# A change to a kernel

A Trainium2 kernel in raw Bass. Each change is traced through the code before it is run; then its result is given, and at the end why.

## The inputs

From the reference program:

~~~python
kernel_name = 'mk_macaron_d1_jaxref_r8_bf0d4b'
_drawn_inputs = setup_inputs
def setup_inputs(seed: int=0):
    np.random.seed(seed)
    _w = jnp.asarray
    def _L0_attn_setup():
        import jax, jax.numpy as jnp
        import numpy as np
        DIM = 128
        HEADS = 16
        HEAD_DIM = 64
        WINDOW = 64
        key = jax.random.key(seed)
        ks = jax.random.split(key, 9)
        s = lambda fan_in: 1.0 / np.sqrt(fan_in)
        x = jax.random.normal(ks[0], (2, 256, DIM), dtype=jnp.float32)
        W1 = jax.random.uniform(ks[1], (DIM, DIM), jnp.float32, -s(DIM), s(DIM))
        b1 = jax.random.uniform(ks[2], (DIM,), jnp.float32, -s(DIM), s(DIM))
        W2 = jax.random.uniform(ks[3], (DIM, DIM), jnp.float32, -s(DIM), s(DIM))
        b2 = jax.random.uniform(ks[4], (DIM,), jnp.float32, -s(DIM), s(DIM))
        Wg = jax.random.uniform(ks[5], (3 * HEADS * HEAD_DIM, DIM), jnp.float32, -s(DIM), s(DIM))
        bg = jax.random.uniform(ks[6], (3 * HEADS * HEAD_DIM,), jnp.float32, -s(DIM), s(DIM))
        Wo = jax.random.uniform(ks[7], (DIM, HEADS * HEAD_DIM), jnp.float32, -s(HEADS * HEAD_DIM), s(HEADS * HEAD_DIM))
        bo = jax.random.uniform(ks[8], (DIM,), jnp.float32, -s(HEADS * HEAD_DIM), s(HEADS * HEAD_DIM))
        return {'x': x, 'W1': W1, 'b1': b1, 'W2': W2, 'b2': b2, 'Wg': Wg, 'bg': bg, 'Wo': Wo, 'bo': bo}
    _L0_attn_in = _L0_attn_setup()
    def _L0_ffn_setup():
        import jax, jax.numpy as jnp
        import numpy as np
        DIM = 128
        HIDDEN = 384
        SCALE = 1.0 / 127.0
        def _dequant(w_int, dtype):
            return w_int.astype(dtype) * jnp.asarray(SCALE, dtype)
        key = jax.random.key(seed)
        k_x, k_g, k_u, k_d = jax.random.split(key, 4)
        x = jax.random.normal(k_x, (4, 256, DIM), dtype=jnp.float32)
        w_gate = jax.random.randint(k_g, (HIDDEN, DIM), -127, 128, dtype=jnp.int32)
        w_up = jax.random.randint(k_u, (HIDDEN, DIM), -127, 128, dtype=jnp.int32)
        w_down = jax.random.randint(k_d, (DIM, HIDDEN), -127, 128, dtype=jnp.int32)
        return {'x': x, 'w_gate': w_gate, 'w_up': w_up, 'w_down': w_down}
    _L0_ffn_in = _L0_ffn_setup()
    _d = {'L0_attn_x': _L0_attn_in['x'], 'L0_attn_W1': _L0_attn_in['W1'], 'L0_attn_b1': _L0_attn_in['b1'], 'L0_attn_W2': _L0_attn_in['W2'], 'L0_attn_b2': _L0_attn_in['b2'], 'L0_attn_Wg': _L0_attn_in['Wg'], 'L0_attn_bg': _L0_attn_in['bg'], 'L0_attn_Wo': _L0_attn_in['Wo'], 'L0_attn_bo': _L0_attn_in['bo'], 'L0_ffn_w_gate': _L0_ffn_in['w_gate'], 'L0_ffn_w_up': _L0_ffn_in['w_up'], 'L0_ffn_w_down': _L0_ffn_in['w_down']}
    _x0 = _d['L0_attn_x']
    _d['L0_attn_x'] = jax.random.normal(jax.random.fold_in(jax.random.key(seed), 1), (4, 1024, 128), dtype=_x0.dtype)
    del _x0
    return _d
def setup_inputs(seed=0):
    import zlib
    import numpy as np
    out = dict(_drawn_inputs(seed))
    spreads = {}
    factors = {'L0_attn_W1': 8.0,
     'L0_attn_b1': 8.0,
     'L0_attn_W2': 8.0,
     'L0_attn_b2': 8.0,
     'L0_attn_Wg': 8.0,
     'L0_attn_bg': 8.0,
     'L0_attn_Wo': 8.0,
     'L0_attn_bo': 8.0}
    for name, (base, spread) in spreads.items():
        noise = np.random.default_rng([zlib.crc32(name.encode()), seed]).standard_normal(out[name].shape)
        drawn = base * np.exp(spread * noise) if base else spread * noise
        out[name] = jnp.asarray(drawn.astype(out[name].dtype))
    for name, factor in factors.items():
        out[name] = (out[name] * factor).astype(out[name].dtype)
    return out
~~~

## The kernel

This version passes the check below. Parts that the changes do not touch are left out, as marked.

~~~python
from contextlib import ExitStack
import concourse.bass as bass
from concourse import mybir
F32 = mybir.dt.float32
F32R = mybir.dt.float32r
BF16 = mybir.dt.bfloat16
I32 = mybir.dt.int32
ALU = mybir.AluOpType
ACT = mybir.ActivationFunctionType
AX = mybir.AxisListType
P = 128
BANK = 512
MASKED = -3.0e38
EPS = 1e-5
class Tally:
    def __init__(self, sem, events, step=1):
        self.sem, self.events, self.step = sem, list(events), step
        self.per_pass = len(self.events) * step
    def after(self, event, turn):
        return (turn + 1) * self.per_pass + (self.events.index(event) + 1) * self.step
    def before(self, event, turn):
        return turn * self.per_pass + (self.events.index(event) + 1) * self.step
def macaron(nc, x, w1t, b1, w2t, b2, wqkvt, bqk, bv, wot, bo, wgatet, wupt, wdownt, out):
    TOK, D = x.shape
    BATCH, N = 4, TOK // 4
    DH, WINDOW = 64, 64
    PAIRS = wot.shape[0] // P
    TURNS = BATCH * PAIRS
    HID = wgatet.shape[1]
    HB = HID // P
    FS = 1.0 / 127.0
    CH = 512
    CHUNKS = TOK // CH
    CT = CH // P
    assert D == P and N == 1024 and CH == BANK
    STEPS = N // P
# ... lines 37 to 40 left out
    T_LAG, PV_LAG = 3, 5
    HEADS = "AB"
    SCORE = (0, 2)
    TRANSPOSED = (4, 5)
    ATTEND = 6
    MISC = 7
    ATTEND_AT = {5: 0, 7: 1, 1: 2, 3: 3}
    OUTPUTS = {6: "o0", 0: "o1", 2: "o2", 4: "o3"}
    JOBS = {1: "v0", 2: "v1", 3: "k0", 4: "k1", 5: "q0", 6: "q1"}
    FIRST = (("k0", 4), ("k1", 5), ("q0", 6))
    JOB_ORDER = list(JOBS.values())
    T_BANK = {"ln1": 1, "ln2": 7}
    DOWN = 0
    WORK = 7
    def mask_pieces(c):
        lo, hi = at_step[c] * P + WINDOW, width[c]
        cuts = [lo] + [b for b in (BANK,) if lo < b < hi] + [hi]
        return [(a // BANK, a % BANK, a - lo, b - a) for a, b in zip(cuts, cuts[1:])]
    with ExitStack() as ctx:
        def sb(name, shape, dt=F32):
            return ctx.enter_context(nc.sbuf_tensor(name, shape, dt))
        def sem(name):
            return ctx.enter_context(nc.semaphore(name))
# ... lines 64 to 68 left out
        b1_sb = sb("b1_sb", [P, 1])
# ... lines 70 to 76 left out
        wff = sb("wff", [P, 2 * HB, P], F32R)
        wdn = sb("wdn", [P, HB, P])
        xres = sb("xres", [P, TOK // P * D])
        h_sb = sb("h_sb", [P, TOK])
        probs = {(c, h): sb(f"probs{c}{h}", [P, blocks[c] * P]) for c in range(STEPS) for h in range(2)}
        probst = [sb(f"probst{k}", [P, 2 * STEPS, 2 * P]) for k in range(2)]
        negmax = sb("negmax", [P, STEPS, 2])
        sums = sb("sums", [P, STEPS, 2])
        recips = sb("recips", [P, STEPS, 2])
        qt = [[sb(f"qt{r}{s}", [P, N], F32R) for s in range(2)] for r in range(2)]
        kt = [[sb(f"kt{r}{s}", [P, N], F32R) for s in range(2)] for r in range(2)]
        wq_sb = sb("wq_sb", [P, PAIRS * P])
        vs = [sb(f"vs{r}", [P, STEPS, P]) for r in range(2)]
        attn = sb("attn", [P, STEPS // 2, 2 * P])
        hslot = [sb(f"hslot{r}", [P, N]) for r in range(2)]
        wslot = [sb(f"wslot{r}", [P, 3, P]) for r in range(2)]
        bslot = [sb(f"bslot{r}", [P, 2]) for r in range(2)]
        LNS = ["ln1", "ln2"]
        xn = {"ln1": [sb(f"xn_ln1{k}", [P, CT, D]) for k in range(2)], "ln2": [sb("xn_ln2", [P, CT, D])]}
        stats = {ln: [sb(f"stats_{ln}{k}", [P, CT, 6]) for k in range(2)] for ln in LNS}
        mv = {ln: [sb(f"mv_{ln}{k}", [P, CT, 2]) for k in range(3)] for ln in LNS}
# ... lines 98 to 104 left out
        y1 = sb("y1", [P, CH])
        iload = sb("iload", [P, 3 * HID], I32)
        bvx = vs[0]
        banks = ctx.enter_context(nc.psum_tensor("banks", [P, 8, BANK], F32))
# ... lines 109 to 114 left out
        zeroed = sem("zeroed")
        bq_scaled = sem("bq_scaled")
        bvx_ready = sem("bvx_ready")
        bo_done = sem("bo_done")
        stored = sem("stored")
        idle = sem("idle")
        class Phase:
            pass
        def phase(name, lns):
            t = Phase()
            T = lambda n, ev, step=1: Tally(sem(f"{name}_{n}"), ev, step)
            t.stat = {ln: T(f"stat_{ln}", [f"{s}{k}" for s in "sa" for k in range(CT)]) for ln in lns}
            t.rstd = {ln: T(f"rstd_{ln}", ["e", "r"]) for ln in lns}
            t.norm = {ln: T(f"norm_{ln}", [f"n{k}" for k in range(CT)] if ln == "ln1" else ["n3"]) for ln in lns}
            t.tr = {ln: T(f"tr_{ln}", ["t"]) for ln in lns}
            t.copied = {ln: T(f"copied_{ln}", ["c"]) for ln in lns}
            t.xlo = T("xlo", ["l"])
            t.gu = T("gu", [f"g{j}" for j in range(HB)] + [f"u{j}" for j in range(HB)])
            t.silu = T("silu", [f"g{j}" for j in range(HB)])
            t.hid = T("hid", [f"h{j}" for j in range(HB)])
            t.down = T("down", ["d"])
            t.x1 = T("x1", ["x"])
            t.biased = T("biased", ["b"])
            t.m1 = T("m1", ["m"])
            t.y1 = T("y1", ["y"])
            t.m2 = T("m2", ["m"])
            t.h = T("h", ["h"])
            return t
        pa, pd = phase("a", LNS), phase("d", LNS[:1])
        T = lambda n, ev, step=1: Tally(sem(n), ev, step)
        by_head = [f"{c}{h}" for c in range(STEPS) for h in HEADS]
        scored = T("scored", by_head)
        maxed = T("maxed", by_head)
        exped = T("exped", by_head)
# ... lines 149 to 156 left out
        qk_high = T("qk_high", ["k0", "k1", "q0", "q1"])
        qk_done = T("qk_done", ["k0", "k1", "q0", "q1"])
        v_done = T("v_done", ["v0", "v1"])
        wo_done = T("wo_done", ["o0", "o1", "o2", "o3"])
        wo_added = T("wo_added", ["o0", "o1", "o2", "o3"])
# ... lines 162 to 175 left out
        def done(eng, tally, event, t):
            if t >= 0:
                eng.wait_ge(tally.sem, tally.after(event, t))
        def chunk(t):
            return slice(t * CH, (t + 1) * CH)
        def give_credits(eng, name):
            for t in credits[name]:
                eng.sem_inc(t.sem, t.per_pass)
        def half(h):
            return slice(DH * h, DH * h + DH)
        def back(i, c, lag):
            return (i, c - lag) if c >= lag else (i - 1, c - lag + STEPS)
        def two_back(i, c):
            p = c // 2
            return (p - 2, i) if p >= 2 else (p + 2, i - 1)
        def last_pair(i, p):
            return (p - 1, i) if p else (STEPS // 2 - 1, i - 1)
        def job_turn(job, i):
            return i + 1 if job[0] in "kq" else i - 1 if job in ("o1", "o2", "o3") else i
        def runs(job, carry, more):
            return more if job[0] in "kq" else carry or job not in ("o1", "o2", "o3")
        block = ctx.enter_context(nc.Block())
        @block.sync
        def _(sp):
# ... lines 200 to 216 left out
            def load_slots(n, r):
                h_at = sp.snap((n // PAIRS) * N) if not isinstance(n, int) else 0
                g_at = sp.snap(n % PAIRS) if not isinstance(n, int) else n
                if not isinstance(n, int):
                    sp.wait_ge(proj.sem, proj.after("v1", n - 2))
                    sp.wait_ge(qk_done.sem, qk_done.after("q1", n - 2))
                if not (isinstance(n, int) and n == 0):
                    sp.wait_ge(slots.sem, slots.after("b", n - 1))
                sp.dma_start(hslot[r][:], h_sb[:, bass.ds(h_at, N)]).then_inc(slots.sem, 16)
                sp.dma_start(wslot[r][:, 1:3, :].unsqueeze(2), w_src[:, 1:3, bass.ds(g_at, 1), :]).then_inc(slots.sem, 16)
                sp.dma_start(wslot[r][:, 0:1, :], wq_sb[:].rearrange("p (g n) -> p g n", n=P)[:, bass.ds(g_at, 1), :]).then_inc(slots.sem, 16)
                sp.dma_start(bslot[r][:].unsqueeze(1), bqk_sb[:, bass.ds(g_at, 1), :]).then_inc(slots.sem, 16)
            sp.wait_ge(bq_scaled, 2)
            sp.wait_ge(pa.h.sem, pa.h.after("h", N // CH - 1))
# ... lines 231 to 237 left out
            with sp.Fori(0, CHUNKS) as t:
                at = sp.snap(t * CT)
                sp.wait_ge(pd.x1.sem, pd.x1.after("x", t))
                sp.dma_start(out_dst[:, bass.ds(at, CT), :], resident[:, bass.ds(at, CT), :]).then_inc(stored, 16)
            sp.wait_ge(stored, 16 * CHUNKS)
        @block.gpsimd
        def _(pool):
# ... lines 245 to 256 left out
            def rstd_of(ph, ln, t):
                done(pool, ph.stat[ln], f"a{CT - 1}", t)
                done(pool, ph.norm[ln], "n3", t - 3)
                pool.sem_inc(idle, 1)
                nc.gpsimd.tensor_scalar(veps[ln][:], mv[ln][t % 3][:, :, 1], EPS, None, ALU.add).then_inc(ph.rstd[ln].sem, 1)
                done(pool, ph.rstd[ln], "e", t)
                nc.gpsimd.tensor_tensor(rstd[ln][t % 3][:], veps[ln][:], mhalf[:], ALU.pow).then_inc(ph.rstd[ln].sem, 1)
            def layernorm(ph, t):
                done(pool, ph.rstd["ln1"], "r", t)
                done(pool, ph.tr["ln1"], "t", t - 2)
                pool.sem_inc(idle, 1)
                for k in range(CT):
                    nc.gpsimd.tensor_scalar(xn["ln1"][t % 2][:, k, :], xres[:, t * CH + k * D:t * CH + (k + 1) * D], mv["ln1"][t % 3][:, k, 0:1],
                                            rstd["ln1"][t % 3][:, k:k + 1], ALU.subtract, ALU.mult).then_inc(ph.norm["ln1"].sem, 1)
            def add_bias(t):
                if t == 0:
                    pool.wait_ge(bo_done, 2)
                done(pool, pa.norm["ln2"], "n3", t)
                here = xres[:, chunk(t)].rearrange("p (k d) -> p k d", d=D)
                nc.gpsimd.tensor_tensor(here, here, bo_all[:].unsqueeze(1).to_broadcast([P, CT, P]), ALU.add).then_inc(pa.biased.sem, 1)
            def feed_forward(ph):
                for t in range(3):
                    rstd_of(ph, "ln1", t)
                    if t < 2:
                        layernorm(ph, t)
                if ph is pa:
                    for c in range(STEPS):
                        if width[c] < blocks[c] * P:
                            for h in range(2):
                                nc.gpsimd.memset(probs[c, h][:, width[c]:], 0.0).then_inc(zeroed, 1)
                for t in range(CHUNKS + 2):
                    if ph is pa and 0 <= t - 2 < CHUNKS:
                        rstd_of(pa, "ln2", t - 2)
                    if t + 2 < CHUNKS:
                        layernorm(ph, t + 2)
                    if ph is pa and 0 <= t - 2 < CHUNKS:
                        add_bias(t - 2)
                    if t + 3 < CHUNKS:
                        rstd_of(ph, "ln1", t + 3)
            feed_forward(pa)
            def normalise(c, i):
                pool.wait_ge(inverted.sem, inverted.after(c, i))
                pool.sem_inc(idle, 1)
                for h in range(2):
                    here = probs[c, h][:, 0:width[c]]
                    nc.gpsimd.tensor_scalar(here, here, recips[:, c, h:h + 1], None, ALU.mult).then_inc(normed.sem, 1)
# ... lines 303 to 307 left out
        def _(act):
            give_credits(act, "scalar")
            def queries_keys(name, n, r, bank=MISC):
                kind, j = name[0], int(name[1])
                act.wait_ge(proj.sem, proj.after(name, n))
                nc.scalar.activation((qt if kind == "q" else kt)[r][0][:, j * BANK:(j + 1) * BANK], banks[:, bank, :], ACT.Identity,
                                     bias=bslot[r][:, 0:1] if kind == "q" else bslot[r][:, 1:2]).then_inc(qk_high.sem, 1)
            def copy_transposed(ph, ln, t):
                done(act, ph.tr[ln], "t", t)
                if ln == "ln1":
                    done(act, ph.gu, f"u{HB - 1}", t - 2)
                    nc.scalar.activation(xth[t % 2][:, 0, :], banks[:, T_BANK[ln], :], ACT.Copy).then_inc(ph.copied[ln].sem, 1)
                else:
                    done(act, ph.m1, "m", t - 1)
                    nc.scalar.activation(x2t[:], banks[:, T_BANK[ln], :], ACT.Copy).then_inc(ph.copied[ln].sem, 1)
            def silus(ph, t):
                for j in range(HB):
                    done(act, ph.gu, f"g{j}", t)
                    done(act, ph.hid, f"h{j}", t - 1)
                    nc.scalar.activation(gated[:, j, :], banks[:, 1 + j, :], ACT.Silu, scale=FS).then_inc(ph.silu.sem, 1)
            def inner(t):
                done(act, pa.m1, "m", t)
                done(act, pa.m2, "m", t - 1)
                nc.scalar.activation(y1[:], banks[:, T_BANK["ln2"], :], ACT.Silu, bias=b1_sb[:]).then_inc(pa.y1.sem, 1)
            def hidden_state(t):
                done(act, pa.m2, "m", t)
                nc.scalar.activation(h_sb[:, chunk(t)], banks[:, T_BANK["ln2"], :], ACT.Identity, bias=b2_sb[:]).then_inc(pa.h.sem, 1)
            def feed_forward(ph):
                copy_transposed(ph, "ln1", 0)
                for t in range(CHUNKS + 3):
                    if t < CHUNKS:
                        silus(ph, t)
                    if ph is pa and t == 0:
                        act.wait_ge(bo_done, 1)
                        nc.scalar.activation(bo_all[:], banks[:, WORK, 0:P], ACT.Copy).then_inc(bo_done, 1)
                    if ph is pa and 0 <= t - 3 < CHUNKS:
                        hidden_state(t - 3)
                    if t + 1 < CHUNKS:
                        copy_transposed(ph, "ln1", t + 1)
                    if ph is pa and 0 <= t - 2 < CHUNKS:
                        copy_transposed(pa, "ln2", t - 2)
                        if t - 2 == CHUNKS - 1:
                            for name, bank in FIRST:
                                queries_keys(name, 0, 0, bank)
                        inner(t - 2)
            feed_forward(pa)
            def exps(c, i):
                act.wait_ge(turned.sem, turned.after((c, groups[c] - 1), i - 1))
                for h in range(2):
                    act.wait_ge(maxed.sem, maxed.after(f"{c}{HEADS[h]}", i))
                    src = banks[:, SCORE[h]:SCORE[h] + 2, :].rearrange("p b n -> p (b n)")[:, 0:width[c]]
                    nc.scalar.activation(probs[c, h][:, 0:width[c]], src, ACT.Exp, bias=negmax[:, c, h:h + 1],
                                         accum_out=sums[:, c, h:h + 1]).then_inc(exped.sem, 1)
            def take(c, g, i):
                act.wait_ge(turned.sem, turned.after((c, g), i))
                act.wait_ge(attended.sem, attended.after(*two_back(i, c)))
                w = min(4, 2 * blocks[c] - 4 * g)
                nc.scalar.activation(probst[c // 2 % 2][:, 4 * g:4 * g + w, c % 2 * P:(c % 2 + 1) * P],
                                     banks[:, TRANSPOSED[g % 2], 0:w * P].rearrange("p (t q) -> p t q", q=P), ACT.Copy).then_inc(taken[0].sem, 1)
            def attention_out(p, i):
                act.wait_ge(attended.sem, attended.after(p, i))
                act.wait_ge(wo_done.sem, wo_done.after(f"o{p}", i - 1))
                nc.scalar.activation(attn[:, p, :], banks[:, ATTEND, 0:2 * P], ACT.Copy).then_inc(attn_out.sem, 1)
            def step(c, i, r, carry=True, more=True):
                ti, tc = back(i, c, T_LAG)
                turning = carry or c >= T_LAG
                if turning:
                    take(tc, 0, ti)
                exps(c, i)
                if turning and groups[tc] > 2:
                    take(tc, 2, ti)
                if c in ATTEND_AT and (carry or c >= PV_LAG):
                    attention_out(ATTEND_AT[c], i if c >= PV_LAG else i - 1)
                job = JOBS.get(c, "none")
                if job[0] in "kq" and runs(job, carry, more):
                    queries_keys(job, job_turn(job, i), 1 - r if job_turn(job, 0) else r)
            queries_keys("q1", 0, 0, 4)
            for c in range(STEPS):
                step(c, 0, 0, carry=False)
            with act.Fori(0, TURNS // 2 - 1) as i2:
                for c in range(STEPS):
                    step(c, i2 * 2 + 1, 1)
                for c in range(STEPS):
                    step(c, i2 * 2 + 2, 0)
            for c in range(STEPS):
                step(c, TURNS - 1, 1, more=False)
            for c in range(PV_LAG):
                if c < T_LAG:
                    take(c + STEPS - T_LAG, 0, TURNS - 1)
                    if groups[c + STEPS - T_LAG] > 2:
                        take(c + STEPS - T_LAG, 2, TURNS - 1)
                if c in ATTEND_AT:
                    attention_out(ATTEND_AT[c], TURNS - 1)
            feed_forward(pd)
        @block.vector
        def _(dve):
            give_credits(dve, "vector")
            nc.vector.memset(ones_row[:], 1.0).then_inc(consts, 1)
            nc.vector.memset(bvx[:], 1.0).then_inc(consts, 1)
            dve.wait_ge(consts, 2)
            def statistics(ph, ln, t):
                done(dve, ph.norm[ln], "n3", t - 3)
                if ln == "ln2":
                    done(dve, ph.x1, "x", t)
                for k in range(CT):
                    nc.vector.bn_stats(stats[ln][t % 2][:, k, :], xres[:, t * CH + k * D:t * CH + (k + 1) * D]).then_inc(ph.stat[ln].sem, 1)
                done(dve, ph.stat[ln], f"s{CT - 1}", t)
                for k in range(CT):
                    nc.vector.bn_aggr(mv[ln][t % 3][:, k, :], stats[ln][t % 2][:, k, :]).then_inc(ph.stat[ln].sem, 1)
            def layernorm2(t):
                done(dve, pa.tr["ln2"], "t", t - 1)
                done(dve, pa.rstd["ln2"], "r", t)
                for k in range(CT):
                    last = nc.vector.tensor_scalar(xn["ln2"][0][:, k, :], xres[:, t * CH + k * D:t * CH + (k + 1) * D], mv["ln2"][t % 3][:, k, 0:1],
                                                   rstd["ln2"][t % 3][:, k:k + 1], ALU.subtract, ALU.mult)
                last.then_inc(pa.norm["ln2"].sem, 1)
            def low(ph, t):
                done(dve, ph.copied["ln1"], "c", t)
                done(dve, ph.gu, f"u{HB - 1}", t - 2)
                nc.vector.tensor_tensor(xth[t % 2][:, 1, :], banks[:, T_BANK["ln1"], :], xth[t % 2][:, 0, :], ALU.subtract).then_inc(ph.xlo.sem, 1)
            def gate(ph, t):
                for j in range(HB):
                    done(dve, ph.silu, f"g{j}", t)
                    done(dve, ph.gu, f"u{j}", t)
                    done(dve, ph.down, "d", t - 2)
                    nc.vector.tensor_tensor(hidden[t % 2][:, j, :], gated[:, j, :], banks[:, 1 + HB + j, :], ALU.mult).then_inc(ph.hid.sem, 1)
            def residual(ph, t):
                done(dve, ph.down, "d", t)
                here = xres[:, chunk(t)]
                nc.vector.scalar_tensor_tensor(out=here, in0=banks[:, DOWN, :], scalar=0.5 * FS * FS, in1=here,
                                               op0=ALU.mult, op1=ALU.add).then_inc(ph.x1.sem, 1)
            def feed_forward(ph):
                if ph is pa:
                    for t in range(3):
                        dve.wait_ge(x_loaded[t], 16)
                        statistics(ph, "ln1", t)
                        if t == 0:
                            dve.wait_ge(ints_loaded, 16 * 3)
                            nc.vector.tensor_copy(wff[:], iload[:, 0:2 * HID].rearrange("p (j n) -> p j n", n=P)).then_inc(weights_ready, 1)
                            nc.vector.tensor_copy(wdn[:], iload[:, 2 * HID:3 * HID].rearrange("p (j n) -> p j n", n=P)).then_inc(weights_ready, 1)
                low(ph, 0)
                if ph is pa:
                    dve.wait_ge(loaded, 16 * 9)
                    for g in range(PAIRS):
                        nc.vector.tensor_scalar(bvx[:, g, :], bvx[:, g, :], bv_sb[:, g:g + 1], None, ALU.mult).then_inc(bvx_ready, 1)
                    nc.vector.tensor_scalar(bqk_sb[:, :, 0], bqk_sb[:, :, 0], DH ** -0.5, None, ALU.mult).then_inc(bq_scaled, 1)
                    nc.vector.tensor_scalar(wq_sb[:], wq_sb[:], DH ** -0.5, None, ALU.mult).then_inc(bq_scaled, 1)
                for t in range(CHUNKS + 2):
                    if t < CHUNKS:
                        gate(ph, t)
                    if ph is pa and 0 <= t - 2 < CHUNKS:
                        layernorm2(t - 2)
                    if t + 1 < CHUNKS:
                        low(ph, t + 1)
                    if t + 3 < CHUNKS:
                        statistics(ph, "ln1", t + 3)
                    if 0 <= t - 1 < CHUNKS:
                        residual(ph, t - 1)
                        if ph is pa:
                            statistics(pa, "ln2", t - 1)
            feed_forward(pa)
            def row_max(c, i):
                for h in range(2):
                    dve.wait_ge(scored.sem, scored.after(f"{c}{HEADS[h]}", i))
                    src = banks[:, SCORE[h]:SCORE[h] + 2, :].rearrange("p b n -> p (b n)")[:, 0:width[c]]
                    nc.vector.tensor_reduce(negmax[:, c, h:h + 1], src, AX.X, ALU.max, negate=True).then_inc(maxed.sem, 1)
            def invert(c, i):
                dve.wait_ge(exped.sem, exped.after(f"{c}B", i))
                nc.vector.reciprocal(recips[:, c, :], sums[:, c, :]).then_inc(inverted.sem, 1)
            def take(c, g, i):
                dve.wait_ge(turned.sem, turned.after((c, g), i))
                dve.wait_ge(attended.sem, attended.after(*two_back(i, c)))
                w = min(4, 2 * blocks[c] - 4 * g)
                nc.vector.tensor_copy(probst[c // 2 % 2][:, 4 * g:4 * g + w, c % 2 * P:(c % 2 + 1) * P],
                                      banks[:, TRANSPOSED[g % 2], 0:w * P].rearrange("p (t q) -> p t q", q=P)).then_inc(taken[1].sem, 1)
            def queries_keys_low(name, n, r, bank=MISC):
                kind, j = name[0], int(name[1])
                dve.wait_ge(qk_high.sem, qk_high.after(name, n))
                high, low = (t[:, j * BANK:(j + 1) * BANK] for t in (qt if kind == "q" else kt)[r])
                nc.vector.scalar_tensor_tensor(out=low, in0=banks[:, bank, :], scalar=bslot[r][:, 0:1] if kind == "q" else bslot[r][:, 1:2],
                                               in1=high, op0=ALU.add, op1=ALU.subtract).then_inc(qk_done.sem, 1)
            def values(name, n, r):
                j = int(name[1])
                dve.wait_ge(proj.sem, proj.after(name, n))
                nc.vector.tensor_copy(vs[r][:, 4 * j:4 * j + 4, :].rearrange("p m d -> p (m d)"), banks[:, MISC, :]).then_inc(v_done.sem, 1)
            def add_output(name, i):
                j = int(name[1])
                first, second = at_step[2 * j:2 * j + 2]
                at = (i // PAIRS) * STEPS + first
                at = at if isinstance(at, int) else dve.snap(at)
                dve.wait_ge(wo_done.sem, wo_done.after(name, i))
                dve.wait_ge(wo_added.sem, wo_added.after(name, i - 1))
                here = xres[:].rearrange("p (k d) -> p k d", d=P)[:, bass.ds(at, 2, step=second - first), :]
                nc.vector.tensor_tensor(here, banks[:, ATTEND, 2 * P:4 * P].rearrange("p (k d) -> p k d", d=P), here, ALU.add).then_inc(wo_added.sem, 1)
            def evict(job, i, r, carry, more):
                if not runs(job, carry, more):
                    return
                if job[0] == "o":
                    if not carry:
                        done(dve, pa.biased, "b", CHUNKS - 1)
                    add_output(job, job_turn(job, i))
                elif job[0] == "v":
                    values(job, i, r)
                else:
                    queries_keys_low(job, job_turn(job, i), 1 - r if job_turn(job, 0) else r)
            def step(c, i, r, carry=True, more=True):
                ti, tc = back(i, c, T_LAG)
                turning = carry or c >= T_LAG
                row_max(c, i)
                if turning and groups[tc] > 1:
                    take(tc, 1, ti)
                job = JOBS.get(c, "none")
                if job[0] == "v":
                    evict(job, i, r, carry, more)
                if turning and groups[tc] > 3:
                    take(tc, 3, ti)
                invert(c, i)
                if c in OUTPUTS:
                    evict(OUTPUTS[c], i, r, carry, more)
                if job[0] in "kq":
                    evict(job, i, r, carry, more)
            for name, bank in FIRST:
                queries_keys_low(name, 0, 0, bank)
            queries_keys_low("q1", 0, 0, 4)
            for c in range(STEPS):
                step(c, 0, 0, carry=False)
            with dve.Fori(0, TURNS // 2 - 1) as i2:
                for c in range(STEPS):
                    step(c, i2 * 2 + 1, 1)
                for c in range(STEPS):
                    step(c, i2 * 2 + 2, 0)
            for c in range(STEPS):
                step(c, TURNS - 1, 1, more=False)
            for t in range(3):
                statistics(pd, "ln1", t)
            for c in range(PV_LAG):
                if c < T_LAG:
                    take(c + STEPS - T_LAG, 1, TURNS - 1)
                    if groups[c + STEPS - T_LAG] > 3:
                        take(c + STEPS - T_LAG, 3, TURNS - 1)
                if c in OUTPUTS:
                    add_output(OUTPUTS[c], TURNS - 1)
            dve.wait_ge(wo_added.sem, wo_added.after("o3", TURNS - 1))
            feed_forward(pd)
        @block.tensor
        def _(pe):
            give_credits(pe, "tensor")
            mm = nc.tensor.matmul
            def transposed(ph, ln, t):
                if ln == "ln1":
                    done(pe, ph.norm[ln], "n3", t)
                    done(pe, ph.silu, "g0", t - 1)
                    src = xn[ln][t % 2]
                else:
                    done(pe, ph.norm[ln], "n3", t)
                    done(pe, pa.h, "h", t - 1)
                    src = xn[ln][0]
                for k in range(CT):
                    last = nc.tensor.transpose(banks[:, T_BANK[ln], k * P:(k + 1) * P], src[:, k, :], ident[:])
                last.then_inc(ph.tr[ln].sem, 1)
            def gate_up(ph, t):
                done(pe, ph.xlo, "l", t)
                for j in range(2 * HB):
                    if j < HB:
                        done(pe, ph.silu, f"g{j}", t - 1)
                    else:
                        done(pe, ph.hid, f"h{j - HB}", t - 1)
                    mm(banks[:, 1 + j, :], wff[:, j, :], xth[t % 2][:, 0, :], start=True, stop=False)
                    mm(banks[:, 1 + j, :], wff[:, j, :], xth[t % 2][:, 1, :], start=False, stop=True).then_inc(ph.gu.sem, 1)
            def down(ph, t):
                done(pe, ph.hid, f"h{HB - 1}", t)
                done(pe, ph.x1, "x", t - 1)
                for k in range(CT):
                    for j in range(HB):
                        last = mm(banks[:, DOWN, k * P:(k + 1) * P], hidden[t % 2][:, j, k * P:(k + 1) * P], wdn[:, j, :],
                                  start=(j == 0), stop=(j == HB - 1))
                    if k == 1 and ph is pa and 0 <= t - 1 < CHUNKS:
                        transposed(pa, "ln2", t - 1)
                last.then_inc(ph.down.sem, 1)
            def inner(t):
                done(pe, pa.copied["ln2"], "c", t)
                mm(banks[:, T_BANK["ln2"], :], w1_sb[:], x2t[:], start=True, stop=True).then_inc(pa.m1.sem, 1)
            def outer(t):
                done(pe, pa.y1, "y", t)
                mm(banks[:, T_BANK["ln2"], :], w2_sb[:], y1[:], start=True, stop=True).then_inc(pa.m2.sem, 1)
            def project(name, n, r, bank=MISC):
                kind, j = name[0], int(name[1])
                if name == "k0":
                    pe.wait_ge(slots.sem, slots.after("b", n))
                w = wslot[r][:, "qkv".index(kind), :]
                bank = banks[:, bank, :]
                if kind != "v":
                    last = mm(bank, w, hslot[r][:, j * BANK:(j + 1) * BANK], start=True, stop=True)
                else:
                    for m in range(4):
                        toks = slice((4 * j + m) * P, (4 * j + m + 1) * P)
                        last = mm(bank[:, m * P:(m + 1) * P], hslot[r][:, toks], w, start=True, stop=True)
                last.then_inc(proj.sem, 1)
            def feed_forward(ph):
                transposed(ph, "ln1", 0)
                if ph is pa:
                    pe.wait_ge(weights_ready, 2)
                for t in range(CHUNKS + 3):
                    if t < CHUNKS:
                        gate_up(ph, t)
                    if ph is pa and t == 0:
                        pe.wait_ge(loaded, 16 * 9)
                        pe.wait_ge(consts, 2)
                        pe.wait_ge(bvx_ready, PAIRS)
                        for g in range(PAIRS):
                            mm(banks[:, WORK, 0:P], bvx[:, g, :], wo_sb[:, g, :], start=(g == 0), stop=False)
                        mm(banks[:, WORK, 0:P], ones_row[:], bo_row[:], start=False, stop=True).then_inc(bo_done, 1)
                    if ph is pa and t == 2:
                        pe.wait_ge(bo_done, 2)
                    if ph is pa and 0 <= t - 3 < CHUNKS:
                        outer(t - 3)
                    if t + 1 < CHUNKS:
                        transposed(ph, "ln1", t + 1)
                    if 0 <= t - 1 < CHUNKS:
                        down(ph, t - 1)
                    elif ph is pa and 0 <= t - 2 < CHUNKS:
                        transposed(pa, "ln2", t - 2)
                        for name, bank in FIRST:
                            project(name, 0, 0, bank)
                    if ph is pa and 0 <= t - 2 < CHUNKS:
                        inner(t - 2)
            pe.wait_ge(gp_const, 6)
            feed_forward(pa)
            def misc_read(job, n):
                if job[0] in "kq":
                    pe.wait_ge(qk_done.sem, qk_done.after(job, n))
                else:
                    pe.wait_ge(v_done.sem, v_done.after(job, n))
            def output(name, i):
                j = int(name[1])
                g_at = (i % PAIRS) * P
                g_at = g_at if isinstance(g_at, int) else pe.snap(g_at)
                pe.wait_ge(attn_out.sem, attn_out.after(j, i))
                w = wo_sb[:].rearrange("p g n -> p (g n)")[:, bass.ds(g_at, P)]
                for b in range(2):
                    last = mm(banks[:, ATTEND, (2 + b) * P:(3 + b) * P], attn[:, j, b * P:(b + 1) * P], w, start=True, stop=True)
                last.then_inc(wo_done.sem, 1)
            def masks(c, i):
                pe.wait_ge(exped.sem, exped.after(*(lambda t, s: (f"{s}B", t))(*back(i, c, 1))))
                for h in range(2):
                    for b, col, m0, w in mask_pieces(c):
                        mm(banks[:, SCORE[h] + b, col:col + w], ident16[:], mask16[:, m0:m0 + w], start=True, stop=False, skip_group_check=True)
            def score(c, i, r):
                masked = {b for b, _, _, _ in mask_pieces(c)}
                if c < 2:
                    pe.wait_ge(qk_done.sem, qk_done.after(("q0", "q1")[c], i))
                edges = list(range(0, width[c], BANK)) + [width[c]]
                for b, (a, z) in enumerate(zip(edges, edges[1:])):
# ... lines 661 to 682 left out
            def attend(p, i, r):
                if p == 0:
                    pe.wait_ge(v_done.sem, v_done.after("v1", i))
                pe.wait_ge(attn_out.sem, attn_out.after(*last_pair(i, p)))
                q, t = last_pair(i, p)
                pe.wait_ge(wo_added.sem, wo_added.after(f"o{q}", t))
                c0, c1 = 2 * p, 2 * p + 1
                for e in range(2):
                    pe.wait_ge(taken[e].sem, taken[e].after((c1, max(k for k in range(groups[c1]) if k % 2 == e)), i))
                for kb in range(blocks[c1]):
                    q = slice(0 if kb < blocks[c0] else P, 2 * P)
                    for h in range(2):
                        last = mm(banks[half(h), ATTEND, q], vs[r][:, kb, half(h)], probst[p % 2][:, 2 * kb + h, q],
                                  start=(kb == 0), stop=(kb == blocks[c1] - 1), skip_group_check=True)
                last.then_inc(attended.sem, 1)
            def turns_of(c, i, gs):
                for g in gs:
                    if g < groups[c]:
                        turn(c, g, i)
            def step(c, i, r, carry=True, more=True, final=False):
                ti, tc = back(i, c, T_LAG)
                turning = carry or c >= T_LAG
                attending = c in ATTEND_AT and (carry or c >= PV_LAG)
                score(c, i, r)
                if turning:
                    turns_of(tc, ti, (0, 1))
                job = JOBS.get(c, "none")
                if c in JOBS and runs(job, carry, more):
                    k = JOB_ORDER.index(job)
                    name, t = (JOB_ORDER[k - 1], i) if k else (JOB_ORDER[-1], i - 1)
                    misc_read(name, job_turn(name, t))
                    project(job, job_turn(job, i), 1 - r if job_turn(job, 0) else r)
                if attending:
                    attend(ATTEND_AT[c], *((i, r) if c >= PV_LAG else (i - 1, 1 - r)))
                if c in OUTPUTS and runs(OUTPUTS[c], carry, more):
                    output(OUTPUTS[c], job_turn(OUTPUTS[c], i))
                if turning:
                    turns_of(tc, ti, (2, 3))
                if not (final and c == STEPS - 1):
                    n, s = (i, c + 1) if c + 1 < STEPS else (i + 1, 0)
                    masks(s, n)
            pe.wait_ge(pa.h.sem, pa.h.after("h", CHUNKS - 1))
            pe.wait_ge(pa.x1.sem, pa.x1.after("x", CHUNKS - 1))
            pe.wait_ge(zeroed, 2 * sum(width[c] < blocks[c] * P for c in range(STEPS)))
            pe.wait_ge(qk_done.sem, qk_done.after("k0", 0))
            project("q1", 0, 0, 4)
            masks(0, 0)
            for c in range(STEPS):
                step(c, 0, 0, carry=False)
            with pe.Fori(0, TURNS // 2 - 1) as i2:
                for c in range(STEPS):
                    step(c, i2 * 2 + 1, 1)
                for c in range(STEPS):
                    step(c, i2 * 2 + 2, 0)
            for c in range(STEPS):
                step(c, TURNS - 1, 1, more=False, final=True)
            for c in range(PV_LAG):
                if c < T_LAG:
                    turns_of(c + STEPS - T_LAG, TURNS - 1, (0, 1, 2, 3))
                if c in ATTEND_AT:
                    attend(ATTEND_AT[c], TURNS - 1, 1)
                if c in OUTPUTS:
                    output(OUTPUTS[c], TURNS - 1)
            pe.wait_ge(wo_added.sem, wo_added.after("o3", TURNS - 1))
            feed_forward(pd)
def kernel(L0_attn_x, L0_attn_W1, L0_attn_b1, L0_attn_W2, L0_attn_b2, L0_attn_Wg, L0_attn_bg, L0_attn_Wo, L0_attn_bo,
           L0_ffn_w_gate, L0_ffn_w_up, L0_ffn_w_down):
    import numpy as np
    import concourse.bacc as bacc
    from concourse.bass_utils import run_bass_kernel_spmd
    x = np.asarray(L0_attn_x)
    bg = np.asarray(L0_attn_bg).reshape(3, -1, P)
    arrays = {
        "x": x.reshape(-1, x.shape[-1]),
        "w1t": np.asarray(L0_attn_W1).T, "b1": np.asarray(L0_attn_b1).reshape(-1, 1),
        "w2t": np.asarray(L0_attn_W2).T, "b2": np.asarray(L0_attn_b2).reshape(-1, 1),
        "wqkvt": np.asarray(L0_attn_Wg).T,
        "bqk": bg[0:2].transpose(2, 1, 0).reshape(P, -1), "bv": bg[2].T,
        "wot": np.asarray(L0_attn_Wo).T, "bo": np.asarray(L0_attn_bo).reshape(1, -1),
        "wgatet": np.asarray(L0_ffn_w_gate).T, "wupt": np.asarray(L0_ffn_w_up).T, "wdownt": np.asarray(L0_ffn_w_down).T,
    }
    nc = bacc.Bacc("TRN2", target_bir_lowering=False, num_devices=1)
    feed, args = {}, []
    for name, a in arrays.items():
        feed[f"in_{name}"] = np.ascontiguousarray(a)
        args.append(nc.dram_tensor(f"in_{name}", a.shape, mybir.dt.from_np(a.dtype), kind="ExternalInput").ap())
    out = nc.dram_tensor("y", arrays["x"].shape, F32, kind="ExternalOutput").ap()
    macaron(nc, *args, out)
    r = run_bass_kernel_spmd(nc, [feed], core_ids=[0])
    return r.results[0]["y"].reshape(x.shape)
~~~

## The check

Each version is built for the chip and then run in the instruction-level simulator with its race detector on. The run must end, and the outputs must be finite and agree with the reference within bounds. A version can fail by a data race, a semaphore race, a deadlock, NaN or inf, wrong values, a read of memory that it has not written, or a refusal by the build. The simulator fills memory that was never written with NaN and refuses most reads of bytes that still belong to an earlier tile.

## Change 1, to the kernel above

~~~diff
--- before.py
+++ after.py
@@ -47,7 +47,7 @@
     ATTEND_AT = {5: 0, 7: 1, 1: 2, 3: 3}
     OUTPUTS = {6: "o0", 0: "o1", 2: "o2", 4: "o3"}
     JOBS = {1: "v0", 2: "v1", 3: "k0", 4: "k1", 5: "q0", 6: "q1"}
-    FIRST = (("k0", 4), ("k1", 5), ("q0", 6))
+    FIRST = {"k0": 4, "k1": 5, "q0": 6, "q1": 3}
     JOB_ORDER = list(JOBS.values())
     T_BANK = {"ln1": 1, "ln2": 7}
     DOWN = 0
@@ -118,6 +118,7 @@
         bo_done = sem("bo_done")
         stored = sem("stored")
         idle = sem("idle")
+        table = sem("table")
         class Phase:
             pass
         def phase(name, lns):
@@ -333,7 +334,8 @@
                 done(act, pa.m2, "m", t)
                 nc.scalar.activation(h_sb[:, chunk(t)], banks[:, T_BANK["ln2"], :], ACT.Identity, bias=b2_sb[:]).then_inc(pa.h.sem, 1)
             def feed_forward(ph):
-                copy_transposed(ph, "ln1", 0)
+                if ph is pa:
+                    copy_transposed(ph, "ln1", 0)
                 for t in range(CHUNKS + 3):
                     if t < CHUNKS:
                         silus(ph, t)
@@ -345,11 +347,19 @@
                     if t + 1 < CHUNKS:
                         copy_transposed(ph, "ln1", t + 1)
                     if ph is pa and 0 <= t - 2 < CHUNKS:
+                        if t - 2 == CHUNKS - 1:
+                            queries_keys("q0", 0, 0, FIRST["q0"])
                         copy_transposed(pa, "ln2", t - 2)
+                        if t - 2 == CHUNKS - 2:
+                            queries_keys("k0", 0, 0, FIRST["k0"])
                         if t - 2 == CHUNKS - 1:
-                            for name, bank in FIRST:
-                                queries_keys(name, 0, 0, bank)
+                            queries_keys("q1", 0, 0, FIRST["q1"])
                         inner(t - 2)
+                        if t - 2 == CHUNKS - 2:
+                            queries_keys("k1", 0, 0, FIRST["k1"])
+                        if t - 2 == CHUNKS - 1:
+                            act.wait_ge(pa.y1.sem, pa.y1.after("y", t - 2))
+                            nc.scalar.activation(negmax[:, 0, 0:1], b1_sb[:], ACT.Exp, scale=0.0).then_inc(table, 1)
             feed_forward(pa)
             def exps(c, i):
                 act.wait_ge(turned.sem, turned.after((c, groups[c] - 1), i - 1))
@@ -381,7 +391,6 @@
                 job = JOBS.get(c, "none")
                 if job[0] in "kq" and runs(job, carry, more):
                     queries_keys(job, job_turn(job, i), 1 - r if job_turn(job, 0) else r)
-            queries_keys("q1", 0, 0, 4)
             for c in range(STEPS):
                 step(c, 0, 0, carry=False)
             with act.Fori(0, TURNS // 2 - 1) as i2:
@@ -396,6 +405,8 @@
                     take(c + STEPS - T_LAG, 0, TURNS - 1)
                     if groups[c + STEPS - T_LAG] > 2:
                         take(c + STEPS - T_LAG, 2, TURNS - 1)
+                if c == 2:
+                    copy_transposed(pd, "ln1", 0)
                 if c in ATTEND_AT:
                     attention_out(ATTEND_AT[c], TURNS - 1)
             feed_forward(pd)
@@ -436,6 +447,12 @@
                 here = xres[:, chunk(t)]
                 nc.vector.scalar_tensor_tensor(out=here, in0=banks[:, DOWN, :], scalar=0.5 * FS * FS, in1=here,
                                                op0=ALU.mult, op1=ALU.add).then_inc(ph.x1.sem, 1)
+            def queries_keys_low(name, n, r, bank=MISC):
+                kind, j = name[0], int(name[1])
+                dve.wait_ge(qk_high.sem, qk_high.after(name, n))
+                high, low = (t[:, j * BANK:(j + 1) * BANK] for t in (qt if kind == "q" else kt)[r])
+                nc.vector.scalar_tensor_tensor(out=low, in0=banks[:, bank, :], scalar=bslot[r][:, 0:1] if kind == "q" else bslot[r][:, 1:2],
+                                               in1=high, op0=ALU.add, op1=ALU.subtract).then_inc(qk_done.sem, 1)
             def feed_forward(ph):
                 if ph is pa:
                     for t in range(3):
@@ -445,8 +462,8 @@
                             dve.wait_ge(ints_loaded, 16 * 3)
                             nc.vector.tensor_copy(wff[:], iload[:, 0:2 * HID].rearrange("p (j n) -> p j n", n=P)).then_inc(weights_ready, 1)
                             nc.vector.tensor_copy(wdn[:], iload[:, 2 * HID:3 * HID].rearrange("p (j n) -> p j n", n=P)).then_inc(weights_ready, 1)
-                low(ph, 0)
                 if ph is pa:
+                    low(ph, 0)
                     dve.wait_ge(loaded, 16 * 9)
                     for g in range(PAIRS):
                         nc.vector.tensor_scalar(bvx[:, g, :], bvx[:, g, :], bv_sb[:, g:g + 1], None, ALU.mult).then_inc(bvx_ready, 1)
@@ -465,6 +482,9 @@
                         residual(ph, t - 1)
                         if ph is pa:
                             statistics(pa, "ln2", t - 1)
+                        if ph is pa and t == CHUNKS:
+                            queries_keys_low("k0", 0, 0, FIRST["k0"])
+                            queries_keys_low("k1", 0, 0, FIRST["k1"])
             feed_forward(pa)
             def row_max(c, i):
                 for h in range(2):
@@ -480,12 +500,6 @@
                 w = min(4, 2 * blocks[c] - 4 * g)
                 nc.vector.tensor_copy(probst[c // 2 % 2][:, 4 * g:4 * g + w, c % 2 * P:(c % 2 + 1) * P],
                                       banks[:, TRANSPOSED[g % 2], 0:w * P].rearrange("p (t q) -> p t q", q=P)).then_inc(taken[1].sem, 1)
-            def queries_keys_low(name, n, r, bank=MISC):
-                kind, j = name[0], int(name[1])
-                dve.wait_ge(qk_high.sem, qk_high.after(name, n))
-                high, low = (t[:, j * BANK:(j + 1) * BANK] for t in (qt if kind == "q" else kt)[r])
-                nc.vector.scalar_tensor_tensor(out=low, in0=banks[:, bank, :], scalar=bslot[r][:, 0:1] if kind == "q" else bslot[r][:, 1:2],
-                                               in1=high, op0=ALU.add, op1=ALU.subtract).then_inc(qk_done.sem, 1)
             def values(name, n, r):
                 j = int(name[1])
                 dve.wait_ge(proj.sem, proj.after(name, n))
@@ -526,9 +540,8 @@
                     evict(OUTPUTS[c], i, r, carry, more)
                 if job[0] in "kq":
                     evict(job, i, r, carry, more)
-            for name, bank in FIRST:
-                queries_keys_low(name, 0, 0, bank)
-            queries_keys_low("q1", 0, 0, 4)
+            queries_keys_low("q0", 0, 0, FIRST["q0"])
+            queries_keys_low("q1", 0, 0, FIRST["q1"])
             for c in range(STEPS):
                 step(c, 0, 0, carry=False)
             with dve.Fori(0, TURNS // 2 - 1) as i2:
@@ -545,6 +558,8 @@
                     take(c + STEPS - T_LAG, 1, TURNS - 1)
                     if groups[c + STEPS - T_LAG] > 3:
                         take(c + STEPS - T_LAG, 3, TURNS - 1)
+                if c == 3:
+                    low(pd, 0)
                 if c in OUTPUTS:
                     add_output(OUTPUTS[c], TURNS - 1)
             dve.wait_ge(wo_added.sem, wo_added.after("o3", TURNS - 1))
@@ -572,6 +587,8 @@
                         done(pe, ph.silu, f"g{j}", t - 1)
                     else:
                         done(pe, ph.hid, f"h{j - HB}", t - 1)
+                    if ph is pd and t == 0 and 1 + j == ATTEND:
+                        pe.wait_ge(wo_added.sem, wo_added.after("o3", TURNS - 1))
                     mm(banks[:, 1 + j, :], wff[:, j, :], xth[t % 2][:, 0, :], start=True, stop=False)
                     mm(banks[:, 1 + j, :], wff[:, j, :], xth[t % 2][:, 1, :], start=False, stop=True).then_inc(ph.gu.sem, 1)
             def down(ph, t):
@@ -604,8 +621,8 @@
                         last = mm(bank[:, m * P:(m + 1) * P], hslot[r][:, toks], w, start=True, stop=True)
                 last.then_inc(proj.sem, 1)
             def feed_forward(ph):
-                transposed(ph, "ln1", 0)
                 if ph is pa:
+                    transposed(ph, "ln1", 0)
                     pe.wait_ge(weights_ready, 2)
                 for t in range(CHUNKS + 3):
                     if t < CHUNKS:
@@ -625,12 +642,16 @@
                         transposed(ph, "ln1", t + 1)
                     if 0 <= t - 1 < CHUNKS:
                         down(ph, t - 1)
+                        if ph is pa and t == CHUNKS:
+                            project("k0", 0, 0, FIRST["k0"])
                     elif ph is pa and 0 <= t - 2 < CHUNKS:
+                        project("q0", 0, 0, FIRST["q0"])
                         transposed(pa, "ln2", t - 2)
-                        for name, bank in FIRST:
-                            project(name, 0, 0, bank)
+                        project("q1", 0, 0, FIRST["q1"])
                     if ph is pa and 0 <= t - 2 < CHUNKS:
                         inner(t - 2)
+                    if ph is pa and t == CHUNKS:
+                        project("k1", 0, 0, FIRST["k1"])
             pe.wait_ge(gp_const, 6)
             feed_forward(pa)
             def misc_read(job, n):
@@ -711,6 +732,8 @@
                     k = JOB_ORDER.index(job)
                     name, t = (JOB_ORDER[k - 1], i) if k else (JOB_ORDER[-1], i - 1)
                     misc_read(name, job_turn(name, t))
+                    if not carry and k == 0:
+                        done(pe, pa.h, "h", CHUNKS - 1)
                     project(job, job_turn(job, i), 1 - r if job_turn(job, 0) else r)
                 if attending:
                     attend(ATTEND_AT[c], *((i, r) if c >= PV_LAG else (i - 1, 1 - r)))
@@ -721,11 +744,8 @@
                 if not (final and c == STEPS - 1):
                     n, s = (i, c + 1) if c + 1 < STEPS else (i + 1, 0)
                     masks(s, n)
-            pe.wait_ge(pa.h.sem, pa.h.after("h", CHUNKS - 1))
             pe.wait_ge(pa.x1.sem, pa.x1.after("x", CHUNKS - 1))
             pe.wait_ge(zeroed, 2 * sum(width[c] < blocks[c] * P for c in range(STEPS)))
-            pe.wait_ge(qk_done.sem, qk_done.after("k0", 0))
-            project("q1", 0, 0, 4)
             masks(0, 0)
             for c in range(STEPS):
                 step(c, 0, 0, carry=False)
@@ -743,7 +763,9 @@
                     attend(ATTEND_AT[c], TURNS - 1, 1)
                 if c in OUTPUTS:
                     output(OUTPUTS[c], TURNS - 1)
-            pe.wait_ge(wo_added.sem, wo_added.after("o3", TURNS - 1))
+                if c == 2:
+                    pe.wait_ge(exped.sem, exped.after(f"{STEPS - 1}B", TURNS - 1))
+                    transposed(pd, "ln1", 0)
             feed_forward(pd)
 def kernel(L0_attn_x, L0_attn_W1, L0_attn_b1, L0_attn_W2, L0_attn_b2, L0_attn_Wg, L0_attn_bg, L0_attn_Wo, L0_attn_bo,
            L0_ffn_w_gate, L0_ffn_w_up, L0_ffn_w_down):
~~~

### Trace

1. The diff, hunk by hunk.
 - `FIRST` becomes a dict and adds q1 on bank 3.
 - New semaphore `table`.
 - ACT `feed_forward`: `copy_transposed("ln1", 0)` runs there only for pa. The k0, k1, q0 and q1 copies are spread over t=8 and t=9. A new Exp writes `negmax[:, 0, 0:1]` and increments `table`.
 - ACT: the q1 copy before step 0 is removed. The tail gains `copy_transposed(pd, "ln1", 0)` at c==2.
 - DVE: `queries_keys_low` moves up. `low(ph, 0)` runs there only for pa. k0 and k1 lows run at t=8, q0 and q1 lows before the steps, and `low(pd, 0)` at tail c==3.
 - PE `gate_up`: a wait on `wo_added` o3 before bank 6 of pd, t=0.
 - PE `feed_forward`: projections k0 (bank 4) and k1 (bank 5) at t=8, q0 (bank 6) and q1 (bank 3) at t=9.
 - PE: the `pa.h` wait for h 7 leaves the head of the attention and reappears before the first v0. The `qk_done` k0 wait goes with the old q1 projection.
 - PE tail: at c==2 it waits on `exped` and runs `transposed(pd, "ln1", 0)`. The `wo_added` wait before pd is removed.

2. Sizes: TOK=4096, CHUNKS=8, HB=3, PAIRS=8, TURNS=32. Gate banks are 1 to 3, up banks 4 to 6, down is 0, ln2 work is 7.

3. Are the projection banks free? At PE t=8, `down(7)` begins with `done(pe, ph.hid, "h2", 7)`. DVE's h2 follows h0 and h1 and waits for silu g2, so banks 3 to 6 have been read for chunk 7. No later `gate_up` exists in pa. The projections follow `down(7)`, and that wait closes this.

4. Event order. PE issues k0, k1, q0, q1; ACT copies k0, k1, q0, q1; DVE lows go k0, k1, q0, q1. This matches `qk_high` and `qk_done`. The list of `proj` is left out, but the issue order is the old one.

5. Can t=8 or t=9 cycle?
 - PE t=8: outer(5), down(7) holding transposed ln2 6, k0, inner(6), k1. ACT t=8: hidden_state(5), copy ln2 6, k0, inner(6), k1. Each ACT wait meets a PE item whose own ACT dependence is earlier.
 - DVE t=8: layernorm2(6), residual(7), ln2 statistics 7, then lows k0 and k1. Nothing PE or ACT does up to k1 needs DVE's t=9.
 - PE t=9: outer(6), q0, transposed ln2 7, q1, inner(7). ACT t=9: hidden_state(6), q0, copy 7, q1, inner(7). `transposed` needs h 6, `inner` needs copy 7; both come earlier on ACT. No cycle.

6. The removed `pa.h` 7 wait. One protected reader is `hidden_state(7)` on bank 7. The first attention write of bank 7 is v0 at c==1, and `if not carry and k == 0: done(pe, pa.h, "h", CHUNKS - 1)` precedes it. Bank 7 is closed. The wait also held all of the first scores behind ACT's stream up to `hidden_state(7)`. That is followed next.

7. The new Exp. ACT at t=9 ends with `inner(7)`, `act.wait_ge(pa.y1.sem, pa.y1.after("y", t - 2))`, then `nc.scalar.activation(negmax[:, 0, 0:1], b1_sb[:], ACT.Exp, scale=0.0).then_inc(table, 1)`. Operands: SBUF in and out, [128,1], legal; `b1_sb` was already used as a bias by `inner`. Value exp(0)=1, finite. Who next touches those bytes? DVE `row_max(0, 0)`, h=0, writes `negmax[:, 0, 0:1]`. Does anything order the two writes?
 - `table` is incremented once and no line waits on it; the name is new, so left-out lines cannot wait on it.
 - `row_max(0, 0)` waits for `scored.after("0A", 0)`, which PE supplies.
 - Before that score PE passes `outer(7)` (y1 7), `pa.x1` x 7, `zeroed`, and `qk_done` q0. Every ACT event in this chain is at or before the completion of y1 7, or is qk_high q0.
 - `masks(0, 0)` waits for `exped` at turn -1: (−1+1)·16+16 = 16, the amount of one credit pass, not a new Exp.
 - DVE's own stream waits for `qk_high` q0 and q1, both before `inner(7)`.
 
 So once y1 7 lands, ACT's Exp and PE's outer(7) are released together, then PE's mask and score and DVE's `row_max` proceed with no link to the Exp. The first ACT signal after the Exp is `pa.h` 7, incremented by `hidden_state(7)`. Formerly PE waited for it before any score; now that wait sits in step c==1, after `score(0, 0, 0)`.

8. Could the left-out part of `score` wait on a later ACT signal? It is partly left out. Later ACT signals before `exps(0, 0)` are only `table` and `pa.h` 7. Printed text gives no sign of an `h` wait in `score`, and the diff adds one elsewhere for exactly that event. ACT `exps(0, 0)` itself needs `maxed` from DVE, so it cannot order the pair. The Trainium skill states that the engines run in parallel and synchronise only through semaphores. The two writes of one [128,1] column are therefore unordered, and the wrong one landing last would replace the row maximum by 1.

9. Bank 3 in `masks(0, 0)`: q1's low may still be reading bank 3 while PE writes SCORE[1] banks 2 or 3. Whether step 0 reaches bank 3 depends on `at_step` and `width`, left out. Step 0 waits for q0, so it sits in the first 512 queries; a piece past column 512 is not shown. Open, not counted. `masks(1, 0)` waits for exped 0B, which follows `row_max(0)`, which follows q1's low on DVE; closed.

10. Tail. PE c==2 waits `exped` 7B of turn 31, so score banks 0 to 3 have been read, then writes bank 1. ACT copies it at c==2, DVE `low` at c==3 releases `gate_up` through `xlo`. Banks 4 and 5 are read before `attend(3)` passes its `taken` waits. Bank 6 has the new o3 wait. Pool's layernorm of pd chunk 0 needs only DVE's `statistics(pd)`, issued before the tail; pool's main loop is left out. `transposed` at c==2 precedes attend 3, and ACT's `attention_out(2)` at c==1 precedes its copy, so no cycle shows.

11. Weighing: the one fault established is the pair of writes to `negmax[:, 0, 0:1]`, ACT's table-warming Exp against DVE's `row_max(0, 0)`, which the `pa.h` wait, before it moved, would have ordered. It does not depend on a schedule for a detector that follows semaphores, and it comes at the start of attention, before the tail. The forecast is a data race; the residual doubt is the hidden part of `score`.

Verdict before the run: it fails with a data race (chance of passing: 12 in 100).

### Result

The version failed with a data race.

~~~text
RaceCondition: Single-core race (core 0)
WRITE(negmax) without proper synchronization with prior op WRITE(negmax) which is Activation instruction #61, but this WRITE is only synchronized with Activation instructions through #60.
Prior Instruction I-742 : ACT Activation wait:S[a_y1]>=9 out=[dt.float32@negmax_set:[[16, 128], [1, 1]]] in=[dt.float32@b1_sb_set:[[1, 128], [1, 1]], 0, 0, 0] func=ActivationFunctionType.Exp  update:S[table]++1
Current Instruction I-1825 : DVE TensorReduce wait:S[scored]>=17 out=[dt.float32@negmax_set:[[16, 128], [1, 1]]] in=[dt.float32@banks_set:[[4096, 128], [1, 192]]] op=AluOpType.max axis=AxisListType.X negate=True  update:S[maxed]++1
~~~

## Trying a fix

Step 7 found this fault. Prior I-742 is ACT's warming Exp (#61), which increments `table`; current I-1825 is DVE's `row_max(0, 0)`, waiting only `scored`>=17 and covered through ACT #60. DVE must wait for `table` before its first step.

~~~diff
--- before.py
+++ after.py
@@ -543,4 +543,5 @@
             queries_keys_low("q0", 0, 0, FIRST["q0"])
             queries_keys_low("q1", 0, 0, FIRST["q1"])
+            dve.wait_ge(table, 1)
             for c in range(STEPS):
                 step(c, 0, 0, carry=False)
~~~

`table` reaches 1 only when the Exp completes, so DVE's first write of `negmax` follows it. The Exp needs y1 7, whose inputs PE and DVE supplied earlier, so no cycle arises. One increment meets one wait outside the loops. The message's 192 columns keep step 0 off bank 3. What could remain is a hidden fault in the overlapped tail or in left-out lines; the printed waits there look complete. Chance of passing: 87 in 100.

The patched version passed the check.

The run confirms that the edge on `table` removes the race and that no other fault shows; the patched version was not run on a chip. The patch cures the fault and keeps the change. It gives up the overlap of the Exp with the first `row_max`. "DVE must wait" is too strong: a PE wait on `table` before the first `score` would order the pair too, holding PE as well.

## Why change 1 failed

The deciding rule is that engines run in parallel and synchronise only through semaphores, as the Trainium skill's overview page says. Before the change, PE's wait on `pa.h` for chunk 7, ACT's next signal after the place of the Exp, stood ahead of all scores.

A chip is exposed too: if Silu's table set lacks exp, the Exp needs a table load of about 2.7 µs by the ScalarE page, so a late 1 could replace the negated maximum before `exps(0, 0)` reads it. Whether outputs then change is not run; normalisation would cancel a constant bias unless exp, the row's sum or its reciprocal overflows or underflows.

The trace in hindsight. Step 7 decided it, with step 8 excluding another ACT signal. Step 9 left open whether step 0 reaches bank 3: the maximum reads 192 columns, below 512, so head B's scores stay in bank 2 and the doubt closes. Step 8 rested on `score`, which is partly left out; the message shows that nothing there orders the pair. The tail in step 10 and the bank reuse in steps 3 and 6 are cleared for the simulator by the patched version, which keeps those lines. The trace named no second fault.

To carry over. When a dummy activation is added to warm a table, or a wait near one is moved, check its output bytes. Either nothing else reads or writes them, or a wait or an explicit drain orders each such access before the dummy starts or after it completes; for an access after it, the increment waited for may be the dummy's own or that of a later compute instruction of its engine.
